# A change to a kernel

A Trainium2 kernel in raw Bass. Each change is traced through the code before it is run; then its result is given, and at the end why.

## The inputs

From the reference program:

~~~python
kernel_name = 'mk_seq_preln_d2_jaxref_r8_146b26'
~~~

The reference program's inputs, by name, type and shape:

~~~text
L0_attn_x: float32 [1, 2048, 128]
L0_attn_w_qkv: float32 [384, 128]
L0_attn_b_qkv: float32 [384]
L0_attn_w_proj: float32 [128, 128]
L0_attn_b_proj: float32 [128]
L0_ffn_w_gate: float32 [352, 128]
L0_ffn_w_up: float32 [352, 128]
L0_ffn_w_down: float32 [128, 352]
L1_attn_w_qkv: float32 [128, 3072]
L1_attn_w_out: float32 [1024, 128]
L1_attn_b_out: float32 [128]
L1_attn_logit_scale: float32 [16, 1, 1]
L1_ffn_ln1_w: float32 [128]
L1_ffn_ln2_w: float32 [128]
L1_ffn_Wq: float32 [128, 128]
L1_ffn_Wk: float32 [128, 32]
L1_ffn_Wv: float32 [128, 32]
L1_ffn_Wo: float32 [128, 128]
L1_ffn_Wr: float32 [128, 8]
L1_ffn_Wg: float32 [8, 128, 256]
L1_ffn_Wu: float32 [8, 128, 256]
L1_ffn_Wd: float32 [8, 256, 128]
~~~

## The kernel

This version passes the check below. Parts that the changes do not touch are left out, as marked.

~~~python
import concourse.bass as bass
from concourse import mybir
from contextlib import ExitStack
from functools import partial
import numpy as np
F32 = mybir.dt.float32
F16 = mybir.dt.float16
BF16 = mybir.dt.bfloat16
U32 = mybir.dt.uint32
ALU = mybir.AluOpType
ACT = mybir.ActivationFunctionType
AX = mybir.AxisListType
P = 128
TOK = 2048
NT = TOK // P
CH = 512
NC = TOK // CH
TPC = CH // P
C = 128
# ... lines 20 to 31 left out
RING = 4
class Chain:
    def __init__(self, eng, sem, base=0):
        self.eng, self.sem, self.base, self.n = eng, sem, base, 0
# ... lines 36 to 57 left out
    def sb(n, shape, dt=F32):
        return ctx.enter_context(nc.sbuf_tensor(name + n, shape, dt))
    sq = sb("sq", [P, NT, C])
    tot, mean, var, dev, rstd, t1, t2 = (sb(n, [P, NT]) for n in ("tot", "mean", "var", "dev", "rstd", "t1", "t2"))
    step = ctx.enter_context(nc.semaphore(name + "step"))
# ... lines 63 to 92 left out
        def sb(n, shape, dt=F32):
            return ctx.enter_context(nc.sbuf_tensor(name + n, shape, dt))
        centred, sq = sb("centred", [P, NT, C]), sb("sq", [P, NT, C])
        tot, mean, var, rstd, dev, t1, t2 = (sb(n, [P, NT]) for n in ("tot", "mean", "var", "rstd", "dev", "t1", "t2"))
        step, to_root, rooted, inv_ready, done, turned, cleared = (
            ctx.enter_context(nc.semaphore(name + n)) for n in (
                "step", "to_root", "rooted", "inv_ready", "done", "turned", "cleared"))
# ... lines 100 to 153 left out
def norm_stage(nc, M, name, src, dst, dstT, subtract_mean=True, weight=None, loads=(), loaded=None,
               clear=()):
    with ExitStack() as ctx:
        vector, scalar, done = norm_rows(nc, M, ctx, name, src, dst, subtract_mean)
        turned = ctx.enter_context(nc.semaphore(name + "turned"))
# ... lines 159 to 194 left out
def local_attention(nc, M, args, norm):
    NQ = 3 * Q4
    SC = float(HD) ** -0.5
    with ExitStack() as ctx:
        def sb(n, shape, dt=F32):
            return ctx.enter_context(nc.sbuf_tensor("la_" + n, shape, dt))
        def sem(n):
            return ctx.enter_context(nc.semaphore("la_" + n))
        wq, wk = sb("wq", [P, NG, NQ]), sb("wk", [P, NG, NQ])
        wv = sb("wv", [P, C])
        wo = sb("wo", [P, NG, C])
# ... lines 206 to 217 left out
        rden = sb("rden", [P, TPC * GH])
        rexp = sb("rexp", [P, TPC, GH, Q4])
        on = sb("on", [P, CH])
# ... lines 221 to 226 left out
        psS = [M.ps[:, n, :] for n in range(3)]
        psB, psO, psD = M.ps[0:Q4, 3, :], M.ps[:, 4, :], M.ps[:, 5, :]
        psM = [M.ps[:, 6 + b, :] for b in range(2)]
        psT = M.ps[:, 6:8, :].bitcast(F16).rearrange("p a b -> p (a b)")
        UNITS = [("q", c, c * CH, (c + 1) * CH) for c in range(NC)]
        UNITS += [("k", c, c * CH, min(PADK, (c + 1) * CH)) for c in range(NC + 1)]
        NU = len(UNITS)
# ... lines 234 to 236 left out
        NS = NC * GH
# ... lines 238 to 242 left out
        def wait(eng, sem, count):
            if count > 0:
                eng.wait_ge(sem, count)
# ... lines 246 to 278 left out
        def make_act(act, g, s):
            for n in range(NU):
                if UNIT_AT[n] == s:
                    kind, c, a, e = UNITS[n]
                    dst, bias, _ = unit(g, n)
                    m = g * (NU + NTOP) + n
                    act.wait_ge(proj, g * NU + n + 1)
                    if n == 0:
                        wait(act, chosen, g * GH)
                    nc.scalar.activation(dst[0:NQ, a:e], psM[m % 2][0:NQ, 0:e - a], ACT.Identity,
                                         bias=bias[:, g:g + 1]).then_inc(q_hi, 1)
            if s == COPY_AT:
                act.wait_ge(mt_turned, g + 1)
                for j in range(2):
                    nc.scalar.activation(q[g % 2][NQ:P, j, :], psT[j * Q4:(j + 1) * Q4, :], ACT.Copy).then_inc(shift_in, 1)
        def make_dve(dve, g, s):
            for n in range(NU):
                if UNIT_AT[n] == s:
                    kind, c, a, e = UNITS[n]
                    dst, bias, r = unit(g, n)
# ... lines 299 to 329 left out
        def score(pe, S):
            g, s = divmod(S, NS)
            c, j = divmod(s, GH)
            K, b = g * NC + c, g % 2
# ... lines 334 to 350 left out
        def values(pe, S):
            g, s = divmod(S, NS)
            c, j = divmod(s, GH)
            K = g * NC + c
# ... lines 355 to 395 left out
        def project_dve(dve, K):
# ... lines 397 to 399 left out
            xs = M.X[:, c * TPC:(c + 1) * TPC, :].rearrange("p t c -> p (t c)")
            nc.vector.tensor_tensor(xs, xs, psD, ALU.add).then_inc(y_added, 1)
        def copy_out(dve, K):
            dve.wait_ge(pv, GH * (K + 1))
            nc.vector.tensor_copy(o[:, K % 2, :], psO).then_inc(o_out, 1)
        STEPS, CHUNKS = NG * NS, NG * NC
        LAGS = (3, 4, 5)
        def late(eng, S, stages):
            for lag, stage in zip(LAGS, stages):
                K, j = divmod(S - lag, GH)
# ... lines 410 to 417 left out
        with nc.Block() as block:
# ... lines 419 to 445 left out
            def _(act):
# ... lines 447 to 449 left out
                for S in range(STEPS):
                    g, s = divmod(S, NS)
                    c, j = divmod(s, GH)
                    K = g * NC + c
# ... lines 454 to 499 left out
def quantize(link, nc, src, dst, scr, n, keep_next=False):
    nb = n // BLK
    u, b, top, inv = (s[:, 0:m] for s, m in zip(scr, (n, n, nb, nb)))
    def blocks(ap):
        return ap.rearrange("p (a i) -> p a i", i=BLK)
    link(nc.vector.tensor_reduce(top, blocks(src), AX.X, ALU.max, apply_absolute_value=True))
# ... lines 506 to 520 left out
def quantized_ffn(nc, M, args, norm):
    WN = 2 * 3 * P + FF
    with ExitStack() as ctx:
        def sb(n, shape, dt=F32):
            return ctx.enter_context(nc.sbuf_tensor("qf_" + n, shape, dt))
        def sem(n):
            return ctx.enter_context(nc.semaphore("qf_" + n))
# ... lines 528 to 546 left out
        def _(dve):
# ... lines 548 to 550 left out
            def rows(c):
# ... lines 552 to 570 left out
            def add(c):
                dve.wait_ge(y_full, c + 1)
                xs = M.X[:, c * TPC:(c + 1) * TPC, :].rearrange("p t c -> p (t c)")
                nc.vector.tensor_tensor(xs, xs, psY, ALU.add).then_inc(y_added, 1)
# ... lines 575 to 590 left out
        def _(act):
# ... lines 592 to 599 left out
            def activate(c, tiles):
                for n in (c * TPC + i for i in tiles):
# ... lines 602 to 604 left out
                    nc.scalar.activation(gate[:, n % 2, :], M.ps[:, 4 + 2 * (n % 2), 0:FF], ACT.Silu).then_inc(act_done, 1)
# ... lines 606 to 608 left out
            for c in range(NC):
                if c + 1 < NC:
                    activate(c + 1, FIRST)
                for m, (a, b) in enumerate(FP):
                    act.wait_ge(h_turned, c + 1)
                    if c >= 1:
                        act.wait_ge(y_full, c)
                    nc.scalar.activation(hqT[0:b - a, m, :], M.ps[0:b - a, m, :], ACT.Copy).then_inc(hT_in, 1)
# ... lines 617 to 621 left out
        def _(pe):
            pe.wait_ge(wq_ready, 1)
            for m in range(3):
                for i, (a, b) in enumerate(FP):
                    src = wq[:, 6 * P + a:6 * P + b] if m == 2 else wq[:, (3 * m + i) * P:(3 * m + i + 1) * P]
                    last = nc.tensor.transpose(M.ps[0:src.shape[1], m, i * P:(i + 1) * P], src, M.identF[:, :])
# ... lines 628 to 639 left out
            def gate_up(c, tiles):
                pe.wait_ge(xT_in, c + 1)
                for i in tiles:
# ... lines 643 to 645 left out
                    xs = xqT[:, c % 2, i * P:(i + 1) * P]
                    nc.tensor.matmul(M.ps[:, 4 + 2 * (n % 2), 0:FF], xs, wT[:, 0, 0:FF], start=True, stop=True).then_inc(gates, 1)
                    nc.tensor.matmul(M.ps[:, 5 + 2 * (n % 2), 0:FF], xs, wT[:, 1, 0:FF], start=True, stop=True).then_inc(ups, 1)
            def turn_hidden(c):
# ... lines 650 to 653 left out
                for m, (a, b) in enumerate(FP):
                    for i in range(TPC):
                        last = nc.tensor.transpose(M.ps[0:b - a, m, i * P:(i + 1) * P], hq[:, c % 2, i, a:b], M.identF[:, :])
                last.then_inc(h_turned, 1)
            def down(c):
                pe.wait_ge(hT_in, 3 * (c + 1))
                if c >= 1:
                    pe.wait_ge(y_added, c)
                for i in range(TPC):
                    for m, (a, b) in enumerate(FP):
                        last = nc.tensor.matmul(psY[:, i * P:(i + 1) * P], hqT[0:b - a, m, i * P:(i + 1) * P],
                                                wT[0:b - a, 2, m * P:(m + 1) * P], start=(m == 0), stop=(m == 2))
                last.then_inc(y_full, 1)
            turn_x(0)
            gate_up(0, range(TPC))
            turn_x(1)
            for c in range(NC):
                if c + 1 < NC:
                    gate_up(c + 1, FIRST)
                turn_hidden(c)
                if c + 1 < NC:
                    gate_up(c + 1, REST)
                down(c)
                if c + 2 < NC:
                    turn_x(c + 2)
DH = 64
NPAIR = NH // 2
LOG_100 = 4.605170185988092
W_UP = 256.0
K_UP, Q_UP = 256.0, 16.0
SAFE = 60.0
def cosine_attention(nc, M, args, norm):
    with ExitStack() as ctx:
        def sb(n, shape, dt=F32):
            return ctx.enter_context(nc.sbuf_tensor("ca_" + n, shape, dt))
        def sem(n):
            return ctx.enter_context(nc.semaphore("ca_" + n))
# ... lines 691 to 696 stand in the diff
        bo = sb("bo", [P, C])
        factor = sb("factor", [P, NH])
        f2 = sb("f2", [P, NH])
# ... lines 700 to 706 stand in the diff
        sq = sb("sq", [P, TPC, 4, DH])
        sums = sb("sums", [P, TPC, 4])
# ... lines 709 to 947 stand in the diff
        PARTS = (slice(0, W3), slice(W3, NPAIR * W3))
        splits = [(w_hi[:, PARTS[0]], w_lo[:, PARTS[0]], w[:, PARTS[0]], W_UP)]
# ... lines 950 to 964 stand in the diff
            nc.scalar.activation(factor[:, :], factor[:, :], ACT.Exp).then_inc(step, 1)
            act.wait_ge(w_in, 64)
            for hi, _, src, up in splits:
# ... lines 968 to 987 stand in the diff
            dve.wait_ge(step, 2)
            nc.vector.tensor_reduce(most[:, :], factor[:, :], AX.X, ALU.max).then_inc(step, 1)
            dve.wait_ge(step, 3)
            nc.vector.tensor_scalar(shift[:, :], most[:, :], -1.0, SAFE, ALU.mult, ALU.add).then_inc(step, 1)
            dve.wait_ge(step, 4)
            nc.vector.tensor_scalar(shift[:, :], shift[:, :], 0.0, None, ALU.min).then_inc(step, 1)
            dve.wait_ge(step, 5)
            nc.vector.scalar_tensor_tensor(out=f2[:, :], in0=factor[:, :], scalar=Q_UP ** 2, in1=factor[:, :], op0=ALU.mult,
                                           op1=ALU.mult).then_inc(step, 1)
            nc.vector.memset(over[:, :, :], 1.0 / K_UP ** 2).then_inc(step, 1)
            dve.wait_ge(step, 7)
            nc.vector.reciprocal(over[:, :, 0:2], f2[:, :].rearrange("p (n h) -> p n h", h=2)).then_inc(step, 1)
            dve.wait_ge(step, 8)
            for n, (hi, lo, src, up) in enumerate(splits):
                dve.wait_ge(hi_in, n + 1)
                nc.vector.scalar_tensor_tensor(out=lo, in0=src, scalar=up, in1=hi, op0=ALU.mult, op1=ALU.subtract
# ... lines 1004 to 1010 stand in the diff
    with ExitStack() as ctx:
        def sb(n, shape, dt=F32):
            return ctx.enter_context(nc.sbuf_tensor("gq_" + n, shape, dt))
        def sem(n):
            return ctx.enter_context(nc.semaphore("gq_" + n))
        wq = sb("wq", [P, NG, 2, NQ])
        wk = sb("wk", [P, 2, NQ])
        wv = sb("wv", [P, GH * HD])
        wo = sb("wo", [P, NG, C])
        cos, sin = sb("cos", [NQ, TOK]), sb("sin", [NQ, TOK])
        maskq = sb("maskq", [P, P], BF16)
        maskk = sb("maskk", [P, P], BF16)
        identB = sb("identB", [P, P], BF16)
        qall = sb("qall", [P, NG, TOK], F16)
        k = sb("k", [P, TOK], F16)
        v = sb("v", [P, NT, GH, Q4])
        q = [sb(f"q{b}", [P, GH, TOK], F16) for b in range(2)]
        part = sb("part", [P, GH, NT, NC])
        top16 = sb("top16", [P, NT, GH])
        mt = sb("mt", [P, NT, GH, Q4], F16)
        prob = sb("prob", [P, 4, 2, CH])
        o = sb("o", [P, 2, CH])
        rden = sb("rden", [P, TPC, GH])
        rexp = sb("rexp", [P, TPC, GH, Q4])
        on = sb("on", [P, CH])
        w_in, proj, qk_raw, turning, qk_rot, qk_hi, qk_lo, vproj, v_in = (
            sem(n) for n in "w_in proj qk_raw turning qk_rot qk_hi qk_lo vproj v_in".split())
# ... lines 1038 to 1040 left out
        def dst(n):
            kind, g, c = units[n]
            cs = slice(c * CH, (c + 1) * CH)
            return (k[0:NQ, cs], k[2 * Q4:NQ, cs], 2 * Q4) if kind == "k" else (qall[0:NQ, g, cs], qall[Q4:2 * Q4, g, cs], Q4)
# ... lines 1045 to 1048 left out
        loads = ((wk[:, :, :], "gq_wk"), (wq[:, :, :, :], "gq_wq"), (cos[:, :], "gq_cos"), (sin[:, :], "gq_sin"),
                 (wv[:, :], "gq_wv"), (wo[:, :, :], "gq_wo"), (maskq[:, :], "gq_maskq"), (maskk[:, :], "gq_maskk"),
                 (identB[:, :], "identB"), (k[NQ:P, :], "gq_krows"))
        norm(loads=[(dst, args[src]) for dst, src in loads], loaded=w_in,
# ... lines 1053 to 1055 left out
        def unit_pe(pe, n):
            kind, g, c = units[n]
# ... lines 1058 to 1060 left out
            for m in range(2):
                lhs = wk[:, m, :] if kind == "k" else wq[:, g, m, :]
                last = nc.tensor.matmul(M.ps[0:NQ, 2 * b + m, :], lhs, M.xT[:, EXT + c * CH:EXT + (c + 1) * CH],
                                        start=True, stop=True)
            last.then_inc(proj, 1)
        def unit_dve(dve, n):
            b, c = n % 2, units[n][2]
            cs = slice(c * CH, (c + 1) * CH)
# ... lines 1069 to 1071 left out
            nc.vector.tensor_tensor(raw[:, b, 0, :], M.ps[0:NQ, 2 * b, :], cos[:, cs], ALU.mult)
            nc.vector.tensor_tensor(raw[:, b, 1, :], M.ps[0:NQ, 2 * b + 1, :], sin[:, cs], ALU.mult).then_inc(qk_raw, 1)
        def unit_pool(pool, n):
            b, c = n % 2, units[n][2]
            cs = slice(c * CH, (c + 1) * CH)
# ... lines 1077 to 1079 left out
            if n >= NFIRST:
                for m, factor in enumerate((cos, sin)):
                    nc.gpsimd.tensor_tensor(raw[:, b, m, :], raw[:, b, m, :], factor[:, cs], ALU.mult).then_inc(turning, 1)
                pool.wait_ge(turning, 2 * (n - NFIRST + 1))
            nc.gpsimd.tensor_tensor(rot[:, b, :], raw[:, b, 0, :], raw[:, b, 1, :], ALU.add).then_inc(qk_rot, 1)
# ... lines 1085 to 1089 left out
        def raw_act(act, n):
# ... lines 1091 to 1093 left out
            nc.scalar.activation(raw[:, b, :, :], M.ps[0:NQ, 2 * b:2 * b + 2, :], ACT.Copy).then_inc(qk_raw, 1)
        def high_act(act, n):
            act.wait_ge(qk_rot, n + 1)
            nc.scalar.activation(dst(n)[0], rot[:, n % 2, :], ACT.Copy).then_inc(qk_hi, 1)
# ... lines 1098 to 1101 left out
        psS = [M.ps[:, 2 * b:2 * b + 2, :] for b in range(2)]
        psO, psD = M.ps[:, 4, :], M.ps[:, 5, :]
# ... lines 1104 to 1108 left out
        STEPS = [(c, kt, jp) for c in range(NC) for kt in range((c + 1) * TPC) for jp in range(2)]
        NS, NTOP = len(STEPS), len(TOPS)
# ... lines 1111 to 1118 left out
        def tops_pe(pe, n, b, units_of_step, alone=False):
# ... lines 1120 to 1141 left out
        def make_pe(pe, n, b, s, alone=False):
            tops_pe(pe, n, b, range(upto[s], upto[s + 1]), alone)
            turn_pe(pe, n, s)
        def make_dve(dve, n, b, s, alone=False):
# ... lines 1146 to 1169 left out
        def make_act(act, n, b, s, alone=False):
            if s == COPY_AT:
                act.wait_ge(mt_turned, n + 2)
                nc.scalar.activation(q[b][NQ:P, 0, :], psT[0:Q4, :], ACT.Copy).then_inc(shift_in, 1)
        def lo_q(c, kt):
            return max(0, kt * P - c * CH)
        def score(pe, n, b, s):
            c, kt, jp = STEPS[s]
            a = lo_q(c, kt)
            diag = kt >= c * TPC
            if s == 0:
                pe.wait_ge(shift_in, (n + 1) * GH + AHEAD)
            pe.wait_ge(probs, n * NS + s + 1)
            for jj in range(2):
                last = nc.tensor.matmul(psS[s % 2][:, jj, a:CH], k[:, kt * P:(kt + 1) * P],
                                        q[b][:, 2 * jp + jj, c * CH + a:(c + 1) * CH], start=True, stop=not diag)
                if diag:
                    last = nc.tensor.matmul(psS[s % 2][:, jj, a:a + P], identB[:, :], maskk[:, :], start=False, stop=True)
            last.then_inc(scores, 1)
        def values(pe, n, b, s):
            c, kt, jp = STEPS[s]
            a = lo_q(c, kt)
            pe.wait_ge(probs, n * NS + s + 3)
            if kt == 0 and jp == 0:
                pe.wait_ge(o_out, n * NC + c + 1 - 1 + AHEAD)
            for jj in range(2):
                j = 2 * jp + jj
                last = nc.tensor.matmul(psO[Q4 * j:Q4 * (j + 1), a:CH], v[:, kt, j, :], prob[:, s % 4, jj, a:CH],
                                        start=(kt == 0), stop=(kt == (c + 1) * TPC - 1))
            last.then_inc(pv, 1)
# ... lines 1200 to 1218 left out
        for s, (c, kt, jp) in enumerate(STEPS):
# ... lines 1220 to 1232 left out
        def attend_pe(pe, n, b, nxt):
# ... lines 1234 to 1254 left out
        def attend_act(act, n, b, nxt):
            for s, (c, kt, jp) in enumerate(STEPS):
                a = lo_q(c, kt)
                act.wait_ge(scores, n * NS + s + 1)
                act.wait_ge(pv, n * NS + s + 1)
                nc.scalar.activation(prob[:, s % 4, :, a:CH], psS[s % 2][:, :, a:CH], ACT.Exp, scale=SC).then_inc(probs, 1)
                if nxt is not None:
                    make_act(act, nxt, 1 - b, s)
        def copy_out(dve, n, c):
            dve.wait_ge(pv, n * NS + 4 + 2 * sum((m + 1) * TPC for m in range(c + 1)))
            nc.vector.tensor_copy(o[:, c % 2, :], psO).then_inc(o_out, 1)
        def finish_dve(dve, n, what, c):
# ... lines 1267 to 1275 left out
            if what == "project":
                dve.wait_ge(y_full, n * NC + c + 1)
                xs = M.xn[:, c * TPC:(c + 1) * TPC, :].rearrange("p t c -> p (t c)")
                nc.vector.tensor_tensor(xs, xs, psD, ALU.add).then_inc(y_added, 1)
        def attend_dve(dve, n, b, nxt):
            for s in range(NS):
                if nxt is not None:
                    make_dve(dve, nxt, 1 - b, s)
                if ends[s] is not None:
                    copy_out(dve, n, ends[s])
                for what, g, c in chunks_late(n, s):
                    finish_dve(dve, g, what, c)
            if nxt is None:
                for what, c in LAST:
                    finish_dve(dve, n, what, c)
# ... lines 1291 to 1298 left out
        with nc.Block() as block:
# ... lines 1300 to 1334 left out
            def _(dve):
                ahead = (shift_in, top_read, top_read, mt_turned, probs, probs, pv, pv, pv, pv, o_out, y_added)
# ... lines 1337 to 1347 left out
FE = 256
def mixture(nc, M, args, norm, out):
    with ExitStack() as ctx:
        def sb(n, shape, dt=F32):
            return ctx.enter_context(nc.sbuf_tensor("mx_" + n, shape, dt))
        def sem(n):
            return ctx.enter_context(nc.semaphore("mx_" + n))
        FT = FE // P
# ... lines 1356 to 1369 left out
        w_in = [sem(f"w_in{b}") for b in range(2)]
# ... lines 1371 to 1373 left out
        NU = NC * FT
# ... lines 1375 to 1380 left out
        def _(sp):
# ... lines 1382 to 1390 left out
            rows = out.rearrange("o (t p) c -> p (o t) c", p=P)
# ... lines 1392 to 1505 left out
            def weigh(e, c):
                dve.wait_ge(y_full, e * NC + c + 1)
                dve.wait_ge(added, e * NC + c + 1)
                V.tensor_tensor(weighed[:, :].rearrange("p (t c) -> p t c", c=C),
                                psY[c % 2].rearrange("p (t c) -> p t c", c=C),
                                spread(gates[:, bass.ds(e, 1), c * TPC:(c + 1) * TPC].rearrange("p a t -> p (a t)"), C),
                                ALU.mult).then_inc(y_read, 1)
                dve.wait_ge(y_read, e * NC + c + 3)
                ts = total[:, c * TPC:(c + 1) * TPC, :].rearrange("p t c -> p (t c)")
                ins = V.tensor_tensor(ts, ts, weighed[:, :], ALU.add)
                ins.then_inc(added, 1)
# ... lines 1517 to 1553 left out
        M = Memory()
        def sb(n, shape, dt=F32):
            return ctx.enter_context(nc.sbuf_tensor(n, shape, dt))
        M.X = sb("x", [P, NT, C])
        M.xn = sb("xn", [P, NT, C])
        M.hn = sb("hn", [P, NT, C])
        M.ln = sb("ln", [P, 2])
        M.den4 = sb("den4", [P, GH])
        M.xT = sb("xT", [P, NTV * P])
        M.identF = sb("identF", [P, P])
        M.identH = sb("identH", [P, P], F16)
        M.heads4 = sb("heads4", [P, GH])
        M.ps = ctx.enter_context(nc.psum_tensor("ps", [P, 8, CH], F32))
# ... lines 1567 to 1609 left out
    inv = (np.float32(1.0) / np.float32(10000.0) ** (np.arange(0, HD, 2, dtype=np.float32) / np.float32(HD))).astype(np.float32)
# ... lines 1611 to 1678 left out
~~~

## The check

Each version is built for the chip and then run in the instruction-level simulator with its race detector on. The run must end, and the outputs must be finite and agree with the reference within bounds. A version can fail by a data race, a semaphore race, a deadlock, NaN or inf, wrong values, a read of memory that it has not written, or a refusal by the build. The simulator fills memory that was never written with NaN and refuses most reads of bytes that still belong to an earlier tile. The race detector takes semaphore waits and drains, with what follows from them, as order. Queue order serves between TensorE's matmuls and transposes, except in the row-tile case below; on another engine it does not order a compute instruction's write after an earlier compute instruction's read, whatever the distance. It also counts as data races, when nothing orders them, two engines on one PSUM bank and 32-partition quadrant, reads included; two matmuls from different row tiles of one tiling mode into one bank and quadrant; and two Pool instructions in which different Q7 cores both read or both write the same 16 partitions, the cores being counted from each operand's start partition. A wait on an engine's compute instruction covers its earlier compute instructions. Most reads of SBUF or PSUM bytes last written under another tensor's name are refused, padding included.

## Change 1, to the kernel above

~~~diff
--- before.py
+++ after.py
@@ -691,6 +691,9 @@
         W3 = 3 * P
         KT = NT
         NSTEP = NC * KT
+        ND = NSTEP // 2
+        DPC = KT // 2
+        STEPS = NPAIR * NSTEP
         w_hi, w_lo = sb("w_hi", [P, NPAIR * W3], F16), sb("w_lo", [P, NPAIR * W3], F16)
         x_hi, x_lo = sb("x_hi", [P, TOK], F16), sb("x_lo", [P, TOK], F16)
         wo = sb("wo", [P, NPAIR * P])
@@ -700,7 +703,7 @@
         most = sb("most", [P, 1])
         shift = sb("shift", [P, 1])
         minus_half = sb("minus_half", [P, TPC * 4])
-        ones = sb("ones", [P, DH])
+        ones = sb("ones", [P, 2])
         qk = sb("qk", [P, NT, 4, DH])
         qkn = sb("qkn", [P, TPC, 4, DH])
         qk16 = sb("qk16", [P, 2, TPC, 4, 2, DH], F16)
@@ -709,239 +712,293 @@
         norm2 = sb("norm2", [P, TPC, 4])
         over = sb("over", [P, NPAIR, 4])
         rnorm = sb("rnorm", [P, TPC, 4])
-        qT = [sb(f"qT{b}", [P, 2, TOK], F16) for b in range(2)]
+        qhh = [sb(f"qhh{b}", [P, 2, TOK], F16) for b in range(2)]
+        qlo = [sb(f"qlo{b}", [P, TOK], F16) for b in range(2)]
         kT = [sb(f"kT{b}", [P, 2, TOK], F16) for b in range(2)]
-        kTs = [sb(f"kTs{b}", [P, 2, TOK], F16) for b in range(2)]
+        khi = [sb(f"khi{b}", [P, TOK], F16) for b in range(2)]
         v = [sb(f"v{b}", [P, KT, P]) for b in range(2)]
         prob = sb("prob", [P, RING, 2, CH])
         w = prob[:, :, :, :].rearrange("p r j n -> p (r j n)")[:, 0:NPAIR * W3]
         acc = sb("acc", [P, 2, 2, CH])
-        rec = sb("rec", [P, CH])
+        rden = sb("rden", [P, 2, 2, TPC])
         on = sb("on", [P, CH])
-        (w_in, step, ready, qkv, qk_in, v_in, squared, reduced, summed, rooted, normed, split_hi, split_lo, turned, t_in, t_swapped,
-         hi_in, lo_in, scores, probs, pv, added, den, inv, o_ready, y_full, y_added) = (sem(n) for n in (
-            "w_in step ready qkv qk_in v_in squared reduced summed rooted normed split_hi split_lo turned t_in t_swapped "
-            "hi_in lo_in scores probs pv added den inv o_ready y_full y_added").split())
+        yw = sb("yw", [P, 2, TPC, C])
+        (w_in, step, ready, qkv, qk_in, v_in, squared, reduced, summed, rooted, normed, split_hi, split_lo, turned, t_in, t_moved,
+         hi_in, lo_in, scores, probs, pv, added, den, rec_in, o_out, y_full, y_read, y_half, y_added) = (sem(n) for n in (
+            "w_in step ready qkv qk_in v_in squared reduced summed rooted normed split_hi split_lo turned t_in t_moved "
+            "hi_in lo_in scores probs pv added den rec_in o_out y_full y_read y_half y_added").split())
         psS = [M.ps[:, 2 * b:2 * b + 2, :] for b in range(2)]
-        psO = [M.ps[:, 4 + b, :] for b in range(2)]
-        psD = M.ps[:, 6, :]
+        psO = [M.ps[:, 4 + 2 * b, :] for b in range(2)]
+        psD = M.ps[:, 5, :]
         psP = M.ps[:, 7, :]
-        PERIOD, TURN, SUM_AT, SPLIT_AT, NU = 12, (4, 7), 6, 10, NC * 2
+        def wait(eng, sem, count):
+            if count > 0:
+                eng.wait_ge(sem, count)
+        PERIOD, TURN, SUM_AT, SPLIT_AT = 6, (4, 5), 4, 7
         PROJECT = {PERIOD * c + i: (c, i) for c in range(NC) for i in range(TPC)}
         TURNS = {PERIOD * (c + 1) + TURN[kind]: (c, kind) for c in range(NC) for kind in range(2)}
         SUMS = {PERIOD * c + SUM_AT: c for c in range(NC)}
         SPLITS = {PERIOD * c + SPLIT_AT: c for c in range(NC)}
+        NU = 2 * NC
+        def turned_before(n, D):
+            return n * NU + sum(d < D for d in TURNS)
+        def projected_before(n, D):
+            return n * NT + sum(d < D for d in PROJECT)
         def projected(t, alone):
             return M.ps[:, t % 4, :] if alone else psP
         def turned_bank(u, alone):
             bank = M.ps[:, 4 + u % 4, :] if alone else psP
             return bank.bitcast(F16).rearrange("p (j n) -> p j n", j=2)
-        def make_pe(pe, n, b, s, alone=False):
-            if s in PROJECT:
-                c, i = PROJECT[s]
+        def make_pe(pe, n, D, alone=False):
+            if D in PROJECT:
+                c, i = PROJECT[D]
                 t = c * TPC + i
-                if not alone:
-                    pe.wait_ge(qk_in, n * NT + t + 1)
-                    pe.wait_ge(v_in, n * NT + t + 1)
-                    if i == 0:
-                        pe.wait_ge(t_in, n * NU + max(c - 1, 0) * 2 + 1)
-                        pe.wait_ge(t_swapped, n * NC + max(c - 1, 0) + 1)
-                elif t >= 4:
-                    pe.wait_ge(qk_in, t - 2)
-                    pe.wait_ge(v_in, t - 2)
-                bank, ts, ws = projected(t, alone)[:, 0:W3], slice(t * P, (t + 1) * P), bass.ds(n * W3, W3)
+                if alone:
+                    wait(pe, qk_in, t - 3)
+                    wait(pe, v_in, t - 3)
+                else:
+                    pe.wait_ge(qk_in, n * NT + t)
+                    pe.wait_ge(v_in, n * NT + t)
+                    pe.wait_ge(t_in, turned_before(n, D))
+                    pe.wait_ge(t_moved, turned_before(n, D))
+                bank, ts, ws = projected(t, alone)[:, 0:W3], slice(t * P, (t + 1) * P), slice(n * W3, (n + 1) * W3)
                 nc.tensor.matmul(bank, x_hi[:, ts], w_hi[:, ws], start=True, stop=False)
                 nc.tensor.matmul(bank, x_hi[:, ts], w_lo[:, ws], start=False, stop=False)
                 nc.tensor.matmul(bank, x_lo[:, ts], w_hi[:, ws], start=False, stop=True).then_inc(qkv, 1)
-            if s in TURNS:
-                c, kind = TURNS[s]
-                pe.wait_ge(split_lo, n * NC + c + 2)
-                if not alone:
-                    if kind == 0:
-                        pe.wait_ge(qk_in, n * NT + min(c + 2, NC) * TPC + 1)
-                        pe.wait_ge(v_in, n * NT + min(c + 2, NC) * TPC + 1)
-                    else:
-                        pe.wait_ge(t_in, n * NU + 2 * c + 2)
-                elif c >= 2:
-                    pe.wait_ge(t_in, 2 * (c - 2) + kind + 2)
-                    pe.wait_ge(t_swapped, c - 2 + kind + 1)
+            if D in TURNS:
+                c, kind = TURNS[D]
+                u = 2 * c + kind
+                pe.wait_ge(split_lo, n * NC + c + 1)
+                if alone:
+                    wait(pe, t_in, u - 3)
+                    wait(pe, t_moved, u - 3)
+                else:
+                    pe.wait_ge(qk_in, projected_before(n, D))
+                    pe.wait_ge(v_in, projected_before(n, D))
+                    pe.wait_ge(t_in, n * NU + u)
+                    pe.wait_ge(t_moved, n * NU + u)
                 for j in range(2):
                     for i in range(TPC):
-                        last = nc.tensor.transpose(turned_bank(2 * c + kind, alone)[:, j, i * P:(i + 1) * P],
+                        last = nc.tensor.transpose(turned_bank(u, alone)[:, j, i * P:(i + 1) * P],
                                                    qk16[:, c % 2, i, 2 * kind + j, :, :].rearrange("p e d -> p (e d)"),
                                                    M.identH[:, :])
                 last.then_inc(turned, 1)
-        def make_act(act, n, b, s, alone=False):
-            if s in PROJECT:
-                t = PROJECT[s][0] * TPC + PROJECT[s][1]
+        def make_act(act, n, D, alone=False):
+            b = n % 2
+            if D in PROJECT:
+                t = PROJECT[D][0] * TPC + PROJECT[D][1]
                 bank = projected(t, alone)
                 act.wait_ge(qkv, n * NT + t + 1)
-                act.wait_ge(normed, n * NC + 1)
+                wait(act, normed, n * NC)
                 nc.scalar.activation(qk[:, t, :, :].rearrange("p a d -> p (a d)"), bank[:, 0:2 * P], ACT.Copy,
                                      scale=1.0 / W_UP).then_inc(qk_in, 1)
                 nc.scalar.activation(v[b][:, t, :], bank[:, 2 * P:W3], ACT.Copy, scale=1.0 / W_UP).then_inc(v_in, 1)
-            if s in SPLITS:
-                c = SPLITS[s]
-                act.wait_ge(normed, n * NC + c + 2)
-                act.wait_ge(turned, n * NU + 2 * c + 1)
+            if D in SPLITS:
+                c = SPLITS[D]
+                act.wait_ge(normed, n * NC + c + 1)
+                wait(act, turned, n * NU + 2 * c - 2)
                 nc.scalar.activation(qk16[:, c % 2, :, :, 0, :].rearrange("p t a d -> p (t a) d"),
                                      qkn[:, :, :, :].rearrange("p t a d -> p (t a) d"), ACT.Copy).then_inc(split_hi, 1)
-            if s in TURNS:
-                c, kind = TURNS[s]
-                act.wait_ge(turned, n * NU + 2 * c + kind + 4)
-                nc.scalar.activation((qT, kT)[kind][b][:, :, c * CH:(c + 1) * CH], turned_bank(2 * c + kind, alone),
-                                     ACT.Copy).then_inc(t_in, 1)
-        def make_dve(dve, n, b, s, alone=False):
-            if s in SUMS and alone:
-                c = SUMS[s]
+            if D in TURNS:
+                c, kind = TURNS[D]
+                cs = slice(c * CH, (c + 1) * CH)
+                act.wait_ge(turned, n * NU + 2 * c + kind + 1)
+                bank = turned_bank(2 * c + kind, alone)
+                if kind == 0:
+                    nc.scalar.activation(qhh[b][0:DH, :, cs], bank[0:DH, :, :], ACT.Copy).then_inc(t_in, 1)
+                else:
+                    nc.scalar.activation(kT[b][:, :, cs], bank, ACT.Copy).then_inc(t_in, 1)
+        def make_dve(dve, n, D, alone=False):
+            b = n % 2
+            if D in SUMS and alone:
+                c = SUMS[D]
                 ts = slice(c * TPC, (c + 1) * TPC)
-                dve.wait_ge(qk_in, (c + 1) * TPC + 1)
+                dve.wait_ge(qk_in, (c + 1) * TPC)
                 nc.vector.tensor_tensor(sq[:, :, :, :], qk[:, ts, :, :], qk[:, ts, :, :], ALU.mult).then_inc(squared, 1)
-            if s in SUMS:
-                dve.wait_ge(squared, n * NC + SUMS[s] + 1)
+            if D in SUMS:
+                c = SUMS[D]
+                dve.wait_ge(squared, n * NC + c + 1)
                 nc.vector.tensor_reduce(sums[:, :, :], sq[:, :, :, :], AX.X, ALU.add).then_inc(reduced, 1)
-                dve.wait_ge(reduced, n * NC + SUMS[s] + 1)
+                dve.wait_ge(reduced, n * NC + c + 1)
                 nc.vector.scalar_tensor_tensor(out=norm2[:, :, :], in0=sums[:, :, :], scalar=1e-24,
-                                               in1=over[:, bass.ds(n, 1), :].broadcast_to([P, TPC, 4]),
+                                               in1=over[:, n:n + 1, :].broadcast_to([P, TPC, 4]),
                                                op0=ALU.max, op1=ALU.mult).then_inc(summed, 1)
-            if s in SPLITS and alone:
-                c = SPLITS[s]
+            if D in SPLITS and alone:
+                c = SPLITS[D]
                 dve.wait_ge(rooted, c + 1)
-                dve.wait_ge(split_lo, c + 1)
+                wait(dve, split_lo, c)
                 scale_rows(nc.vector, c).then_inc(normed, 1)
-            if s in SPLITS:
-                c = SPLITS[s]
+            if D in SPLITS:
+                c = SPLITS[D]
                 dve.wait_ge(split_hi, n * NC + c + 1)
                 hi, lo = (qk16[:, c % 2, :, :, e, :].rearrange("p t a d -> p (t a) d") for e in range(2))
                 nc.vector.tensor_tensor(lo, qkn[:, :, :, :].rearrange("p t a d -> p (t a) d"), hi,
                                         ALU.subtract).then_inc(split_lo, 1)
-            if TURNS.get(s - 1, (0, 0))[1] == 1:
-                c, kind = TURNS[s - 1]
+            if D in TURNS:
+                c, kind = TURNS[D]
                 bank, cs = turned_bank(2 * c + kind, alone), slice(c * CH, (c + 1) * CH)
-                dve.wait_ge(t_in, n * NU + 2 * c + kind + 2)
-                nc.vector.tensor_copy(kTs[b][0:DH, :, cs], bank[DH:P, :, :])
-                nc.vector.tensor_copy(kTs[b][DH:P, :, cs], bank[0:DH, :, :]).then_inc(t_swapped, 1)
+                dve.wait_ge(t_in, n * NU + 2 * c + kind + 1)
+                if kind == 0:
+                    nc.vector.tensor_copy(qhh[b][DH:P, :, cs], bank[0:DH, :, :])
+                    nc.vector.tensor_copy(qlo[b][0:DH, cs], bank[DH:P, 0, :])
+                    nc.vector.tensor_copy(qlo[b][DH:P, cs], bank[DH:P, 1, :]).then_inc(t_moved, 1)
+                else:
+                    nc.vector.tensor_copy(khi[b][0:DH, cs], bank[0:DH, 0, :])
+                    nc.vector.tensor_copy(khi[b][DH:P, cs], bank[0:DH, 1, :]).then_inc(t_moved, 1)
         def scale_rows(engine, c):
             ta = TPC * 4
             return engine.tensor_tensor(qkn[:, :, :, :].rearrange("p t a d -> p (t a) d"),
                                         qk[:, c * TPC:(c + 1) * TPC, :, :].rearrange("p t a d -> p (t a) d"),
                                         rnorm[:, :, :].rearrange("p t a -> p (t a)").unsqueeze(2).broadcast_to([P, ta, DH]),
                                         ALU.mult)
-        def make_pool(pool, n, alone=False):
-            for c in range(NC):
-                ts = slice(c * TPC, (c + 1) * TPC)
-                if not alone:
-                    pool.wait_ge(qk_in, n * NT + (c + 1) * TPC + 1)
-                    pool.wait_ge(summed, n * NC + c + 1)
-                    nc.gpsimd.tensor_tensor(sq[:, :, :, :], qk[:, ts, :, :], qk[:, ts, :, :], ALU.mult).then_inc(squared, 1)
-                pool.wait_ge(summed, n * NC + c + 2)
-                pool.wait_ge(normed, n * NC + c + 1)
-                nc.gpsimd.tensor_tensor(rnorm[:, :, :], norm2[:, :, :], minus_half[:, :].rearrange("p (t a) -> p t a", a=4),
-                                        ALU.pow).then_inc(rooted, 1)
-                if not alone:
-                    pool.wait_ge(rooted, n * NC + c + 1)
-                    pool.wait_ge(split_lo, n * NC + c + 1)
-                    scale_rows(nc.gpsimd, c).then_inc(normed, 1)
-        def score(pe, n, b, s):
+        def make_pool(pool, n, c, alone=False):
+            K = n * NC + c
+            ts = slice(c * TPC, (c + 1) * TPC)
+            if not alone:
+                pool.wait_ge(qk_in, n * NT + (c + 1) * TPC)
+                wait(pool, summed, K)
+                nc.gpsimd.tensor_tensor(sq[:, :, :, :], qk[:, ts, :, :], qk[:, ts, :, :], ALU.mult).then_inc(squared, 1)
+            pool.wait_ge(summed, K + 1)
+            wait(pool, normed, K)
+            nc.gpsimd.tensor_tensor(rnorm[:, :, :], norm2[:, :, :], minus_half[:, :].rearrange("p (t a) -> p t a", a=4),
+                                    ALU.pow).then_inc(rooted, 1)
+            if not alone:
+                pool.wait_ge(rooted, K + 1)
+                wait(pool, split_lo, K)
+                scale_rows(nc.gpsimd, c).then_inc(normed, 1)
+        def where(G):
+            n, s = divmod(G, NSTEP)
             c, kt = divmod(s, KT)
-            pe.wait_ge(probs, n * NSTEP + s + 1)
-            if s == 0:
-                pe.wait_ge(t_in, n * NU + NU + 1)
-                pe.wait_ge(t_swapped, n * NC + NC + 1)
+            return n, c, kt, n * NC + c
+        def score_whole(pe, G):
+            n, c, kt, K = where(G)
+            b = n % 2
+            wait(pe, probs, G - 1)
+            if G % NSTEP == 0:
+                pe.wait_ge(t_in, (n + 1) * NU)
+                pe.wait_ge(t_moved, (n + 1) * NU)
             for j in range(2):
-                qs = qT[b][:, j, c * CH:(c + 1) * CH]
-                nc.tensor.matmul(psS[s % 2][:, j, :], kT[b][:, j, kt * P:(kt + 1) * P], qs, start=True, stop=False)
-                last = nc.tensor.matmul(psS[s % 2][:, j, :], kTs[b][:, j, kt * P:(kt + 1) * P], qs, start=False, stop=True)
+                nc.tensor.matmul(psS[G % 2][:, j, :], kT[b][:, j, kt * P:(kt + 1) * P], qhh[b][:, j, c * CH:(c + 1) * CH],
+                                 start=True, stop=False)
+        def score_rest(pe, G):
+            n, c, kt, K = where(G)
+            b = n % 2
+            for j in range(2):
+                rows = slice(j * DH, (j + 1) * DH)
+                last = nc.tensor.matmul(psS[G % 2][:, j, :], khi[b][rows, kt * P:(kt + 1) * P], qlo[b][rows, c * CH:(c + 1) * CH],
+                                        start=False, stop=True)
             last.then_inc(scores, 1)
-        def values(pe, n, b, s):
-            c, kt = divmod(s, KT)
-            pe.wait_ge(probs, n * NSTEP + s + 3)
+        def values(pe, G):
+            n, c, kt, K = where(G)
+            pe.wait_ge(probs, G + 1)
             if kt == 0:
-                pe.wait_ge(o_ready, n * NC + c + 1)
+                wait(pe, y_read, K - 1)
             for j in range(2):
-                last = nc.tensor.matmul(psO[c % 2][j * DH:(j + 1) * DH, :], v[b][:, kt, j * DH:(j + 1) * DH],
-                                        prob[:, s % RING, j, :], start=(kt == 0), stop=(kt == KT - 1))
+                last = nc.tensor.matmul(psO[c % 2][j * DH:(j + 1) * DH, :], v[n % 2][:, kt, j * DH:(j + 1) * DH],
+                                        prob[:, G % RING, j, :], start=(kt == 0), stop=(kt == KT - 1))
             last.then_inc(pv, 1)
-        def denominators(pe, n, c):
-            pe.wait_ge(added, n * NSTEP + (c + 1) * KT + RING)
-            pe.wait_ge(y_added, n * NC + c + 1)
+        def denominators(pe, K):
+            pe.wait_ge(added, (K + 1) * KT)
+            wait(pe, y_read, K)
             for j in range(2):
-                last = nc.tensor.matmul(psD[j * DH:(j + 1) * DH, :], ones[:, :], acc[:, c % 2, j, :], start=True, stop=True)
+                for i in range(TPC):
+                    x = 2 * (j * TPC + i)
+                    last = nc.tensor.matmul(psD[:, x:x + 2], acc[:, K % 2, j, i * P:(i + 1) * P], ones[:, :], start=True, stop=True)
             last.then_inc(den, 1)
-        def project(pe, n, c):
-            pe.wait_ge(o_ready, n * NC + c + 3)
+        def y_banks(K):
+            return M.ps[:, 4 + K % 2:6 + K % 2, :]
+        def project(pe, K):
+            n = K // NC
+            pe.wait_ge(o_out, K + 1)
+            pe.wait_ge(rec_in, K + 1)
             for i in range(TPC):
-                last = nc.tensor.matmul(psD[:, i * P:(i + 1) * P], on[:, i * P:(i + 1) * P], wo[:, bass.ds(n * P, P)],
-                                        start=True, stop=True)
+                for j in range(2):
+                    rows = slice(j * DH, (j + 1) * DH)
+                    last = nc.tensor.matmul(y_banks(K)[:, j, i * P:(i + 1) * P], on[rows, i * P:(i + 1) * P],
+                                            wo[rows, n * P:(n + 1) * P], start=True, stop=True)
             last.then_inc(y_full, 1)
-        DEN_AT, PROJ_AT = 2, 7
-        def attend_pe(pe, n, b, nxt, prev):
-            for s in range(NSTEP):
-                if s + 1 < NSTEP:
-                    score(pe, n, b, s + 1)
-                elif nxt is not None:
-                    score(pe, nxt, 1 - b, 0)
-                if nxt is not None:
-                    make_pe(pe, nxt, 1 - b, s)
-                values(pe, n, b, s)
-                c, kt = divmod(s, KT)
-                pair, chunk = (n, c - 1) if c else (prev, NC - 1)
-                if kt == DEN_AT and pair is not None:
-                    denominators(pe, pair, chunk)
-                if kt == PROJ_AT and pair is not None:
-                    project(pe, pair, chunk)
-            if nxt is None:
-                denominators(pe, n, NC - 1)
-                project(pe, n, NC - 1)
-        def attend_act(act, n, b, nxt, prev):
-            for s in range(NSTEP):
-                act.wait_ge(scores, n * NSTEP + s + 1)
-                act.wait_ge(pv, n * NSTEP + s + 1)
-                act.wait_ge(added, n * NSTEP + s + 1)
-                nc.scalar.activation(prob[:, s % RING, :, :], psS[s % 2], ACT.Exp, bias=shift[:, 0:1],
-                                     scale=1.0 / (K_UP * Q_UP)).then_inc(probs, 1)
-                if nxt is not None:
-                    make_act(act, nxt, 1 - b, s)
-        def finish(dve, n, c):
-            dve.wait_ge(den, n * NC + c + 1)
-            nc.vector.reciprocal(rec[:, :], psD).then_inc(inv, 1)
-            dve.wait_ge(inv, n * NC + c + 1)
-            dve.wait_ge(pv, n * NSTEP + (c + 1) * KT + RING)
-            nc.vector.tensor_tensor(on[:, :], psO[c % 2], rec[:, :], ALU.mult).then_inc(o_ready, 1)
-        def add(dve, n, c):
-            dve.wait_ge(y_full, n * NC + c + 1)
-            xs = M.X[:, c * TPC:(c + 1) * TPC, :].rearrange("p t c -> p (t c)")
-            nc.vector.tensor_tensor(xs, xs, psD, ALU.add).then_inc(y_added, 1)
-        def attend_dve(dve, n, b, nxt, prev):
-            for s in range(NSTEP):
-                c, kt = divmod(s, KT)
-                pair, chunk = (n, c - 1) if c else (prev, NC - 1)
-                a = acc[:, c % 2, :, :]
-                dve.wait_ge(probs, n * NSTEP + s + 3)
-                if kt == 0:
-                    nc.vector.tensor_copy(a, prob[:, s % RING, :, :]).then_inc(added, 1)
-                else:
-                    dve.wait_ge(added, n * NSTEP + s + RING)
-                    nc.vector.tensor_tensor(a, a, prob[:, s % RING, :, :], ALU.add).then_inc(added, 1)
-                if nxt is not None:
-                    make_dve(dve, nxt, 1 - b, s)
-                if kt == DEN_AT and pair is not None:
-                    finish(dve, pair, chunk)
-                if kt == PROJ_AT and pair is not None:
-                    add(dve, pair, chunk)
-            if nxt is None:
-                finish(dve, n, NC - 1)
-                add(dve, n, NC - 1)
-        def pairs(eng, make, attend, first=None):
-            for s in range(NSTEP):
-                make(eng, 0, 0, s, alone=True)
-            if first is not None:
-                first(eng, 0, 0, 0)
-            attend(eng, 0, 0, 1, None)
-            with eng.Fori(0, NPAIR // 2 - 1) as i:
-                attend(eng, 2 * i + 1, 1, 2 * i + 2, 2 * i)
-                attend(eng, 2 * i + 2, 0, 2 * i + 3, 2 * i + 1)
-            attend(eng, NPAIR - 1, 1, None, NPAIR - 2)
+        DEN_AT, PROJ_AT = 1, 3
+        def attend_pe(pe):
+            for G in range(0, STEPS, 2):
+                n, D = G // NSTEP, G % NSTEP // 2
+                if n + 1 < NPAIR:
+                    make_pe(pe, n + 1, D)
+                if G + 2 < STEPS:
+                    score_whole(pe, G + 2)
+                    score_whole(pe, G + 3)
+                    score_rest(pe, G + 2)
+                    score_rest(pe, G + 3)
+                values(pe, G)
+                values(pe, G + 1)
+                K = where(G)[3] - 1
+                if K >= 0 and D % DPC == DEN_AT:
+                    denominators(pe, K)
+                if K >= 0 and D % DPC == PROJ_AT:
+                    project(pe, K)
+            denominators(pe, NPAIR * NC - 1)
+            project(pe, NPAIR * NC - 1)
+        def exps(act, G):
+            act.wait_ge(scores, G + 1)
+            wait(act, pv, G - RING + 1)
+            wait(act, added, G - RING + 1)
+            nc.scalar.activation(prob[:, G % RING, :, :], psS[G % 2], ACT.Exp, bias=shift[:, 0:1],
+                                 scale=1.0 / (K_UP * Q_UP)).then_inc(probs, 1)
+        def copy_out(act, K):
+            act.wait_ge(pv, (K + 1) * KT)
+            wait(act, y_full, K)
+            nc.scalar.activation(on[:, :], psO[K % 2], ACT.Copy).then_inc(o_out, 1)
+        def attend_act(act):
+            for G in range(0, STEPS, 2):
+                n, D = G // NSTEP, G % NSTEP // 2
+                exps(act, G)
+                exps(act, G + 1)
+                K = where(G)[3] - 1
+                if K >= 0 and D % DPC == 0:
+                    copy_out(act, K)
+                if n + 1 < NPAIR:
+                    make_act(act, n + 1, D)
+            copy_out(act, NPAIR * NC - 1)
+        def invert(dve, K):
+            dve.wait_ge(den, K + 1)
+            nc.vector.reciprocal(rden[:, K % 2, :, :].rearrange("p j i -> p (j i)"), psD[:, 0:4 * TPC:2]).then_inc(rec_in, 1)
+        def weigh(dve, K):
+            dve.wait_ge(y_full, K + 1)
+            dve.wait_ge(rec_in, K + 1)
+            wait(dve, y_added, K)
+            nc.vector.tensor_tensor(yw[:, :, :, :].rearrange("p j i c -> p j i c"),
+                                    y_banks(K).rearrange("p j (i c) -> p j i c", c=C),
+                                    rden[:, K % 2, :, :].unsqueeze(3).broadcast_to([P, 2, TPC, C]),
+                                    ALU.mult).then_inc(y_read, 1)
+        def accumulate(dve, G):
+            n, c, kt, K = where(G)
+            a = acc[:, K % 2, :, :]
+            dve.wait_ge(probs, G + 1)
+            if kt == 0:
+                wait(dve, den, K - 1)
+                nc.vector.tensor_copy(a, prob[:, G % RING, :, :]).then_inc(added, 1)
+            else:
+                dve.wait_ge(added, G)
+                nc.vector.tensor_tensor(a, a, prob[:, G % RING, :, :], ALU.add).then_inc(added, 1)
+        def attend_dve(dve):
+            for G in range(0, STEPS, 2):
+                n, D = G // NSTEP, G % NSTEP // 2
+                accumulate(dve, G)
+                accumulate(dve, G + 1)
+                if n + 1 < NPAIR:
+                    make_dve(dve, n + 1, D)
+                K = where(G)[3] - 1
+                if K >= 0 and D % DPC == DEN_AT:
+                    invert(dve, K)
+                if K >= 0 and D % DPC == PROJ_AT:
+                    weigh(dve, K)
+            invert(dve, NPAIR * NC - 1)
+            weigh(dve, NPAIR * NC - 1)
+        def add_pool(pool, K):
+            pool.wait_ge(y_read, K + 1)
+            xs = M.X[:, K % NC * TPC:(K % NC + 1) * TPC, :]
+            nc.gpsimd.tensor_tensor(xs, xs, yw[:, 0, :, :], ALU.add).then_inc(y_half, 1)
+            pool.wait_ge(y_half, K + 1)
+            nc.gpsimd.tensor_tensor(xs, xs, yw[:, 1, :, :], ALU.add).then_inc(y_added, 1)
         loads = ((w, "ca_w"), (factor[:, :], "ca_ls"), (bo[:, :], "ca_bo"), (wo[:, :], "ca_wo"))
         norm(loads=[(dst, args[src]) for dst, src in loads], loaded=w_in)
         block = ctx.enter_context(nc.Block())
@@ -950,15 +1007,19 @@
         splits += [(x_hi[:, c * CH:(c + 1) * CH], x_lo[:, c * CH:(c + 1) * CH], M.xT[:, EXT + c * CH:EXT + (c + 1) * CH], 1.0)
                    for c in range(NC)]
         splits += [(w_hi[:, PARTS[1]], w_lo[:, PARTS[1]], w[:, PARTS[1]], W_UP)]
-        def first_score(pe, n, b, s):
-            pe.wait_ge(lo_in, len(splits))
-            score(pe, n, b, s)
         @block.tensor
         def _(pe):
             pe.wait_ge(w_in, 64)
             pe.wait_ge(ready, 1)
             pe.wait_ge(lo_in, 1 + NC)
-            pairs(pe, make_pe, attend_pe, first_score)
+            for D in range(ND):
+                make_pe(pe, 0, D, alone=True)
+            pe.wait_ge(lo_in, len(splits))
+            score_whole(pe, 0)
+            score_whole(pe, 1)
+            score_rest(pe, 0)
+            score_rest(pe, 1)
+            attend_pe(pe)
         @block.scalar
         def _(act):
             act.wait_ge(step, 1)
@@ -968,20 +1029,27 @@
                 nc.scalar.activation(hi, src, ACT.Copy, scale=up).then_inc(hi_in, 1)
             act.wait_ge(step, 8)
             act.wait_ge(lo_in, len(splits))
-            pairs(act, make_act, attend_act)
+            for D in range(ND):
+                make_act(act, 0, D, alone=True)
+            attend_act(act)
         @block.gpsimd
         def _(pool):
             pool.wait_ge(step, 8)
-            make_pool(pool, 0, alone=True)
-            with pool.Fori(1, NPAIR) as n:
-                make_pool(pool, n)
+            for c in range(NC):
+                make_pool(pool, 0, c, alone=True)
+            pool.wait_ge(ready, 2)
+            for n in range(NPAIR):
+                for c in range(NC):
+                    if n and c == 0:
+                        add_pool(pool, n * NC - 1)
+                    if n + 1 < NPAIR:
+                        make_pool(pool, n + 1, c)
+                    if c:
+                        add_pool(pool, n * NC + c - 1)
+            add_pool(pool, NPAIR * NC - 1)
         @block.vector
         def _(dve):
-            ahead = ((qk_in, v_in, t_in, t_swapped, summed, normed, split_lo, probs, probs, o_ready, o_ready, y_added)
-                     + (turned,) * 3 + (pv,) * RING + (added,) * RING)
-            for i, s in enumerate(ahead):
-                nc.vector.memset(minus_half[:, :], -0.5).then_inc(s, 1)
-                dve.wait_ge(s, ahead[:i + 1].count(s))
+            nc.vector.memset(minus_half[:, :], -0.5)
             nc.vector.memset(ones[:, :], 1.0).then_inc(ready, 1)
             dve.wait_ge(w_in, 64)
             nc.vector.tensor_scalar(factor[:, :], factor[:, :], LOG_100, None, ALU.min).then_inc(step, 1)
@@ -1004,7 +1072,9 @@
                                                ).then_inc(lo_in, 1)
             nc.vector.tensor_tensor(M.X[:, :, :], M.X[:, :, :], bo[:, :].unsqueeze(1).broadcast_to([P, NT, C]),
                                     ALU.add).then_inc(ready, 1)
-            pairs(dve, make_dve, attend_dve)
+            for D in range(ND):
+                make_dve(dve, 0, D, alone=True)
+            attend_dve(dve)
 def causal_attention(nc, M, args, norm):
     NQ = 3 * Q4
     SC = float(HD) ** -0.5
~~~

### Trace

1. The diff, hunk by hunk.
- Constants ND, DPC and STEPS are added.
- `ones` shrinks to [P, 2].
- `qhh`, `qlo`, `khi` replace `qT`, `kTs`; `rden` and `yw` replace `rec`. The semaphores are renamed.
- `psO` becomes banks 4 and 6, `psD` bank 5; `psP` stays bank 7. The schedule becomes PERIOD 6 over D.
- make_pe, make_act, make_dve and make_pool use plain counts in place of pre-incremented ones.
- Scores split into `score_whole` and `score_rest`. Denominators use `acc` as stationary. `project` gives one bank per head into `y_banks(K)`. ACT copies out, DVE weighs, Pool adds into `M.X`.
- The block bodies unroll, and the `ahead` memsets go.

2. Schedule. NT=KT=16, NC=4, NSTEP=64, ND=32, DPC=8. Projections run at D=6c..6c+3, sums at 4,10,16,22, splits at 7,13,19,25, turns at 10,11,16,17,22,23,28,29. All lie below 32.

3. Operands of the scores. `qk16` is transposed as (e d), so bank rows 0:64 are hi and 64:128 are lo. `qhh` holds hi in both halves (ACT rows 0:64, DVE rows 64:128), and `kT` holds hi, lo. The whole product is khi·qhi + klo·qhi. `qlo` and `khi` stack head 0 at rows 0:64 and head 1 at 64:128, so the rest adds khi·qlo. Only lo·lo is dropped, about 2^-22 relative. `score_whole` at G%64==0 waits `t_in` and `t_moved` at (n+1)*8, so all these bytes are written first.

4. Could `score_rest` conflict across row tiles? j=0 is row tile 0 into bank 2(G%2), j=1 is row tile 64 into the next bank, so the two never share a bank. The preceding `score_whole` on each bank spans all 128 rows, which is another tiling mode, and matmuls complete in program order by the Trainium skill's tensor engine page. The next write of that bank waits `probs`. In `project`, j=0 and j=1 again take separate banks. Bank 5 takes row tile 64 for even K and row tile 0 for odd K; between them lies `wait(pe, y_read, K)` in `denominators`. No pair is left open.

5. Banks in the alone phase. Project t writes bank t%4 after `qk_in`, `v_in` reach t-3, so t-4 is evacuated. Turn u writes 4+u%4 after both counts reach u-3. Score 0 waits `t_in` 8, later on ACT than `v_in` 16, so banks 0..3 are free; `t_moved` 8 frees 4..7. In bank 7, project t waits t earlier evacuations plus `turned_before`; a turn waits `projected_before` and u. DVE reads a turned bank only after ACT's `t_in`.

6. Banks 4 to 6. K=0: values bank 4, project banks 4,5. K=1: values bank 6, project 5,6. During project(0) values write bank 6. Values of K=2 wait `y_read` 1, so weigh(0) has left bank 4. `project` waits `o_out` K+1 and `rec_in` K+1, so copy_out and invert have read banks 4/6 and 5. denominators(1) waits `y_read` 1 before bank 5. copy_out(1) reads bank 6 while weigh(0) reads 4,5: disjoint.

7. Denominators. `psD[:, x:x+2]` with x=2(4j+i) gives query-row sums; `psD[:, 0:16:2]` has 8 columns, matching rden's (j i). Each is a single start/stop matmul, so the bank-wide bit clearing harms nothing. `acc[K%2]` is rewritten after `den` K-1, covering chunk K-2.

8. Buffers reused. prob slot G%4: exps waits `pv` and `added` at G-3, covering G-4. `v[b]` for n+1 is written at D=0 of pair n: the two exps only reach `pv` 64n-2, which leaves values 64n-2 and 64n-1 uncovered; yet copy_out(4n-1) runs before make_act and waits `pv` 64n, which covers them. `on` is rewritten after `y_full` K. `qhh`, `kT`: ACT has waited for pair n's scores, so pair n-1's are finished; DVE follows through `t_in`.

9. DVE same-engine hazards. invert(K) rewrites rden[K%2] after `den` K+1, which needed `y_read` K, past weigh(K-2). weigh's `yw` waits `y_added` K. `sums` and `norm2` rewrites follow `squared`, which Pool issues after `summed` K and after its earlier pow; alone, `rooted` does the same. `qk16` slot c%2 waits `turned` at 2c-2, the turn of c-2; for c=0 that is n*8-2, the previous pair's c=2.

10. Pool. The pow waits `normed` K before rewriting `rnorm`; scale_rows waits `rooted` K+1 and `split_lo` K. add_pool's second add waits `y_half` K+1. The same `M.X` chunk was last written at K-4, ordered by weigh(K)'s `y_added` K and then `y_read`. The bias add is covered by `ready` 2. Operands are SBUF only. `minus_half` and `ones` precede the DVE increments of `step` and `ready` waited upon.

11. Can `squared` and `normed`, incremented by DVE then Pool, race? Pool's first increment follows `qk_in` 20, and ACT reached that after `normed` 4, which DVE issues after its alone waits on `squared`. Pool's first `normed` likewise follows `split_lo` 4. Ordered.

12. Deadlock. Pool runs make(1,0), make(1,1), add(0), make(1,2), add(1), make(1,3), add(2), then add(3), make(2,0). add(0) needs weigh at D=11, before sums at 16; add(1) needs weigh(1) at D=19, where make_dve's split needs make(1,2), issued earlier. add(3) needs D=3 of the next pair, before its sums at 4. weigh(1) needs `y_added` 1, add(0). PE iteration D needs exps of D; exps of D need scores from D-1. project at 3 and weigh at 3 follow copy_out at 0 and invert at 1, and invert follows denominators at D=1. The tail calls run in the same order. No cycle is found.

13. Values and build. Unnormalised `on` reaches about e^60·2048, within fp32, and rden about 1e-29 stays normal. Normalising after the per-head product is linear. weigh takes one PSUM input and one SBUF input. Space grows by 4096+64-2048-248 = 1864 bytes per partition; the total cannot be formed. The 29 semaphore names match.

14. Nothing found fails. The riskiest access is the half-row accumulation onto the whole-row scores, closed by the separate banks per row tile; next is `v[b]`, closed by copy_out's `pv` wait. The forecast is a pass.

Verdict before the run: it passes the check (chance of passing: 79 in 100).

### Result

The version passed the check. It also gave the right result on a Trainium2 chip.

## Why change 1 passed

A near version deadlocked:

~~~text
DeadlockException: Deadlock detected!
simulate(): machine quiescent with 48 timeline(s) still parked — deadlock:
  core 0 I-10587: parked on SemWait { wait: SyncWait { sync_type: semaphore, id: 170, ant_name: Some("ca_turned"), wait_mode: sem_ge_imm, wait_value: Some(12), wait_reg: None }, receive_overhead_ns: 8 }
  core 0 I-13202: parked on SemWait { wait: SyncWait { sync_type: semaphore, id: 183, ant_name: Some("ca_y_read"), wait_mode: sem_ge_imm, wait_value: Some(2), wait_reg: None }, receive_overhead_ns: 35 }
[cut]
~~~

From that version to this one:

~~~diff
--- before.py
+++ after.py
@@ -729,6 +729,6 @@
             "hi_in lo_in scores probs pv added den rec_in o_out y_full y_read y_half y_added").split())
         psS = [M.ps[:, 2 * b:2 * b + 2, :] for b in range(2)]
-        psO = [M.ps[:, 4 + b, :] for b in range(2)]
-        psD = M.ps[:, 6, :]
+        psO = [M.ps[:, 4 + 2 * b, :] for b in range(2)]
+        psD = M.ps[:, 5, :]
         psP = M.ps[:, 7, :]
         def wait(eng, sem, count):
@@ -907,5 +907,5 @@
             last.then_inc(den, 1)
         def y_banks(K):
-            return M.ps[:, 4 + K % 2:7:2 - K % 2, :]
+            return M.ps[:, 4 + K % 2:6 + K % 2, :]
         def project(pe, K):
             n = K // NC
@@ -1041,10 +1041,10 @@
             for n in range(NPAIR):
                 for c in range(NC):
-                    if n * NC + c >= 1 and c != 1:
-                        add_pool(pool, n * NC + c - 1)
+                    if n and c == 0:
+                        add_pool(pool, n * NC - 1)
                     if n + 1 < NPAIR:
                         make_pool(pool, n + 1, c)
-                    if c == 1:
-                        add_pool(pool, n * NC)
+                    if c:
+                        add_pool(pool, n * NC + c - 1)
             add_pool(pool, NPAIR * NC - 1)
         @block.vector
~~~

The place most likely to break is the order on Pool in `cosine_attention`. `add_pool(1)` waits for `y_read` 2, which `weigh(1)` gives only at D=19 of pair 0. DVE must first pass the sums at D=16, where `make_dve` waits for `squared` 7. That increment is on the first compute instruction of `make_pool` with n=1, c=2.

This version issues `make_pool(pool, n + 1, c)` before `if c:` / `add_pool(pool, n * NC + c - 1)`, so `squared` 7 comes ahead of the wait.

The near version's `n * NC + c >= 1 and c != 1` put `add_pool(1)` first at c=2. Pool then waits for DVE, and DVE for Pool. The message shows a wait on `ca_y_read` for 2, likely Pool's. The wait on `ca_turned` for 12 fits ACT at the D=17 turn: DVE stopped at D=16 gives no `t_moved` 11, so PE cannot transpose. The rule comes from the code: a wait issued on an engine's queue holds back the increments issued behind it. The two printed waits fit the cycle; DVE's wait on `squared` is not among them.

At c=0 `add_pool` still comes first, safely: its `weigh` is at D=3, before the sums at 4.

The trace in hindsight. The forecast was right. Step 12 decided it: it listed Pool's order with make(1,2) before add(1), and set weigh(1) at D=19 against the Pool work that DVE needs first. DVE's earliest need of make(1,2) is the `squared` wait at D=16, earlier than the split at D=19 that the step names; both lie ahead of weigh(1). The result settles the two risks of step 14, row tiles and `v[b]` reuse, for the checker. The space total was left unformed, and the build accepted it.

To carry over. When one in-order queue both feeds a pipeline and drains its results, place each drain's wait against the schedule step that releases it, and check that every increment needed before that step is issued ahead of the wait.
